# A change to a kernel

A Trainium2 kernel in raw Bass. Each change is traced through the code before it is run; then its result is given, and at the end why.

## The inputs

From the reference program:

~~~python
kernel_name = 'mk_dlrm_tower_d1_rec_r8_26dc84'
~~~

The reference program's inputs, by name, type and shape:

~~~text
dense_ctx: float32 [512, 16]
ids: int32 [512, 26]
tbl_0: float32 [125000, 32]
tbl_1: float32 [1250, 32]
tbl_2: float32 [12500, 32]
tbl_3: float32 [125000, 32]
tbl_4: float32 [125000, 32]
tbl_5: float32 [12500, 32]
tbl_6: float32 [12500, 32]
tbl_7: float32 [125000, 32]
tbl_8: float32 [12500, 32]
tbl_9: float32 [125000, 32]
tbl_10: float32 [12500, 32]
tbl_11: float32 [125000, 32]
tbl_12: float32 [125000, 32]
tbl_13: float32 [1250, 32]
tbl_14: float32 [1000, 32]
tbl_15: float32 [1250, 32]
tbl_16: float32 [12500, 32]
tbl_17: float32 [12500, 32]
tbl_18: float32 [1250, 32]
tbl_19: float32 [1250, 32]
tbl_20: float32 [1000, 32]
tbl_21: float32 [1000, 32]
tbl_22: float32 [1000, 32]
tbl_23: float32 [1250, 32]
tbl_24: float32 [1250, 32]
tbl_25: float32 [1250, 32]
W_top1: float32 [272, 512]
b_top1: float32 [512]
W_top2: float32 [512, 256]
b_top2: float32 [256]
W_top3: float32 [256, 1]
L0_rec_W1: float32 [128, 26, 26]
L0_rec_b1: float32 [128]
L0_rec_W2: float32 [128, 128, 26]
L0_rec_b2: float32 [128]
~~~

## The kernel

This version passes the check below.

~~~python
import concourse.bass as bass
from concourse import mybir
from contextlib import ExitStack
B, F, K, H = 512, 26, 32, 128
P = 128
TILES = B // P
Q = P // K
CH = P // Q
NA, NB = 14, 12
HA, HB = NA // 2, NB // 2
ONE = F
NF = F + 1
WA, WB = 3, 2
SA, SB = WA + 1, WB + 1
QA, QB = HA * SA, HB * SB + HB // 2
IA, IB = 2 * QA, 2 * QB
PA = IA + HA * HA
PBO = IB + 1 + HB * HB
RB = PBO + NB
CROSS = PA + PBO
PAIRS = CROSS + NB * NA
PK = 64
XA, XB = HA + WA, HB + WB
EB = 2 * XA
EW = EB + 2 * XB
COL_ONE, COL_B = NA, NA + 1
GB = NB // 2
D_IN, M1, M2 = 16, 512, 256
EG = 4
NE = CH // EG
PARTS = ((0, 8), (8, 24))
L1_AT = 2
BANK = 512
def pair_columns():
    half_a = [(x, (x + s - WA) % HA) for s in range(SA) for x in range(HA)]
    half_b = [(x, (x + s) % HB) for s in range(SB) for x in range(HB)] + [(x, x + SB) for x in range(HB // 2)]
    shifted = lambda pairs, f: [(x + f, y + f) for x, y in pairs]
    across = lambda f, n: [(f + x, f + n + y) for x in range(n) for y in range(n)]
    a = half_a + shifted(half_a, HA) + across(0, HA)
    b = shifted(half_b, NA) + shifted(half_b, NA + HB) + [(ONE, ONE)] + across(NA, HB)
    return a + b + [(a, NA + b) for b in range(NB) for a in range(NA)]
def build(nc, ids, tables, w1_xy, w1_yx, w2, b2, dense, wt1, bt1, wt2, bt2, wt3, ident_in, out):
    fp32, i32 = mybir.dt.float32, mybir.dt.int32
    ALU, ACT = mybir.AluOpType, mybir.ActivationFunctionType
    ctx = ExitStack()
    with ctx:
        def sb(name, shape, dt=fp32):
            return ctx.enter_context(nc.sbuf_tensor(name, shape, dt))
        def sem(name):
            return ctx.enter_context(nc.semaphore(name))
        idx = sb("idx", [P, TILES, F], i32)
        rows = sb("rows", [P, F, K])
        ex = sb("ex", [P, CH, EW])
        bd = sb("bd", [P, CH, Q, NF])
        prod = sb("prod", [P, CH, PA + RB])
        TA = sb("TA", [PA, 1 + NB, P])
        TB = sb("TB", [RB, NA + 1, P])
        PTA = sb("PTA", [PK + IA, HA, P])
        PTB = sb("PTB", [PK + IB + 1, HB, P])
        gram = sb("gram", [GB * NA, 2, P])
        w1a = sb("w1a", [H, PAIRS])
        w1b = sb("w1b", [H, PAIRS])
        w1s = sb("w1s", [H, PAIRS])
        w2s = sb("w2s", [H, F, H])
        Fw = sb("Fw", [H, F, CROSS])
        Fa = sb("Fa", [H, 2 * XA, NB, 2 * XA])
        Fb = sb("Fb", [H, 2 * XB, 2 * XB, NA])
        Fa1 = sb("Fa1", [H, XA, XA, HA])
        Fa2 = sb("Fa2", [H, XA, HA, XA])
        Fb1 = sb("Fb1", [H, XB, XB, HB])
        Fb2 = sb("Fb2", [H, XB, HB, XB])
        wA = sb("wA", [PA, NB, H])
        wB = sb("wB", [PBO, NA, H])
        wPA = sb("wPA", [PK + IA, HA, H])
        wPB = sb("wPB", [PK + IB + 1, HB, H])
        v1 = sb("v1", [P, 4, H])
        ident = sb("identity", [P, P])
        b2s = sb("b2s", [H, 1])
        b2k = sb("b2k", [H, 1])
        den = sb("den", [D_IN, B])
        t1 = sb("t1", [P, 3, M1])
        t2 = sb("t2", [P, M1 // P, M2])
        t3 = sb("t3", [P, M2 // P])
        c1 = sb("c1", [P, M1 // P])
        c2 = sb("c2", [P, M2 // P])
        Z = sb("Z", [P, 2, P])
        hd = sb("hd", [P, M1 // P, B])
        h1 = sb("h1", [P, M1 // P, P])
        h2 = sb("h2", [P, M2 // P, P])
        Y = sb("Y", [1, B])
        scrap = sb("scrap", [1, 1])
        ps = [ctx.enter_context(nc.psum_tensor(f"ps{i}", [P, BANK], fp32)) for i in range(8)]
        psA, psB = ps[0:2], ps[2:4]
        psZ = ps[5], ps[4]
        psH1, psH2 = ps[6:8]
        psY = psH2[0:1, M2:M2 + P]
        psV = ps[3]
        ids_in, pairs_in, ident_in_sb = sem("ids_in"), sem("pairs_in"), sem("identity_in")
        W2_CUTS = ((NA, NA + 4), (NA + 4, F), (0, NA // 2), (NA // 2, NA))
        w2_in = [sem(f"w2_part{n}_in") for n in range(len(W2_CUTS))]
        top_in = sem("top_in")
        a_rows, b_rows = sem("a_rows_gathered"), sem("b_rows_gathered")
        a_taken, b_taken = sem("a_rows_transposed"), sem("b_rows_transposed")
        b2_in, b2_ready = sem("b2_in"), sem("b2_ready")
        cleared, ones_set, gap_set = sem("cleared"), sem("ones_set"), sem("gaps_set")
        w1_sum, w1_ready = sem("w1_summed"), sem("w1_ready")
        f_done = sem("f_in_psum")
        f_kept = [sem("f_in_sbuf_by_act"), sem("f_in_sbuf_by_dve")]
        tr_done = sem("transposed_in_psum")
        tr_kept = [sem("transposed_in_sbuf_by_act"), sem("transposed_in_sbuf_by_dve")]
        v_done, v_kept = sem("z1_weights_in_psum"), sem("z1_weights_in_sbuf")
        a_wrapped, b_wrapped = sem("a_fields_repeated"), sem("b_fields_repeated")
        bd_a, bd_b = sem("a_fields_in_block_diagonal"), sem("b_fields_in_block_diagonal")
        a_prods, b_prods = sem("a_products_ready"), sem("b_products_ready")
        hd_done, hd_kept, h1_sum = sem("dense_part_in_psum"), sem("dense_part_in_sbuf"), sem("h1_summed")
        a_mom_done, b_mom_done = sem("a_moments_in_psum"), sem("b_moments_in_psum")
        a_mom_kept, b_mom_kept = sem("a_moments_in_sbuf"), sem("b_moments_in_sbuf")
        a1_a2_copies, fold_copies, fold_step = sem("a1_a2_copies"), sem("fold_copies"), sem("fold_step")
        inner_folded, w_folded = sem("inner_weights_folded"), sem("mixed_weights_folded")
        gram_in = sem("gram_in")
        z_done, z_kept = sem("z_in_psum"), sem("z_in_sbuf")
        h1_done, h1_kept = sem("h1_in_psum"), sem("h1_in_sbuf")
        h2_done, h2_kept = sem("h2_in_psum"), sem("h2_in_sbuf")
        y_done, y_kept = sem("y_in_psum"), sem("y_in_sbuf")
        out_done = sem("out_written")
        by_dve = [n % 2 == 1 and n < 14 for n in range(F)]
        taken = lambda n: sum(d == by_dve[n] for d in by_dve[:n + 1])
        f_order = list(range(NA, F)) + list(range(NA))
        def in_banks(slots):
            return [slots[i:i + 4] for i in range(0, len(slots), 4)]
        early = in_banks([("PB", j) for j in range(NA, F)]) + in_banks([("PA", j) for j in range(NA)])
        late = in_banks([("A", j) for j in range(NA, F)]) + in_banks([("B", j) for j in range(NA)])
        banks = early + late
        weights_by_dve = [n >= len(early) and (n - len(early)) % 2 == 1 for n in range(len(banks))]
        weights_taken = lambda n: sum(d == weights_by_dve[n] for d in weights_by_dve[:n + 1])
        block = ctx.enter_context(nc.Block())
        def view(tensor, start, steps):
            base = tensor[:]
            return bass.AP(base.tensor, base.offset + start, [list(base.ap[0])] + ([[s, n] for s, n in steps if n > 1] or [[1, 1]]))
        def diagonal(copy, q, first, width, lo, n, col):
            part = slice(q * K, (q + 1) * K)
            src = ex[part, :, first:first + 2 * width].rearrange("p c (u f) -> p c u f", u=2)[:, :, :, lo:lo + n]
            return copy(bd[part, :, q, col:col + 2 * n].rearrange("p c (u f) -> p c u f", u=2), src)
        def take_f(copy, n):
            j, bank = f_order[n], ps[n % 8]
            copy(Fw[:, j, :], bank[:, 0:CROSS])
            if j < NA:
                mixed = bank[:, CROSS:PAIRS].rearrange("h (b u a) -> h b u a", b=NB, u=2)
                to = Fa[:, j // HA * XA + WA + j % HA].rearrange("h b (u a) -> h b u a", u=2)
                copy(to[:, :, :, 0:WA], mixed[:, :, :, HA - WA:])
                return copy(to[:, :, :, WA:], mixed)
            j -= NA
            mixed = bank[:, CROSS:PAIRS].rearrange("h (u b a) -> h u b a", u=2, a=NA)
            to = Fb[:, j // HB * XB + j % HB].rearrange("h (u b) a -> h u b a", u=2)
            copy(to[:, :, HB:, :], mixed[:, :, 0:WB, :])
            return copy(to[:, :, 0:HB, :], mixed)
        def take_moments(copy, kind, k):
            def put(dst, rows, start, n, col):
                src = (psA if kind == "A" else psB)[k % 2][0:rows, 0:EG * Q * NF]
                return copy(dst[start:start + rows].rearrange("p j (q c) -> p c q j", q=Q)[:, k * EG:(k + 1) * EG],
                            src.rearrange("p (c q j) -> p c q j", c=EG, q=Q)[:, :, :, col:col + n])
            if kind == "A":
                put(TA, PA, 0, 1 + NB, COL_ONE)
                put(PTA, IA, 0, HA, 0)
                return put(PTA, IA, PK, HA, HA)
            put(TB, RB, 0, NA + 1, 0)
            put(PTB, IB + 1, 0, HB, COL_B)
            return put(PTB, IB + 1, PK, HB, COL_B + HB)
        def take_weights(copy, n):
            src = ps[4 + n % 4][:].rearrange("p (s h) -> p s h", h=H)
            runs = []
            for s, (kind, j) in enumerate(banks[n]):
                if kind == "A":
                    place = (wA, 0, PA, j - NA)
                elif kind == "B":
                    place = (wB, 0, PBO, j)
                elif kind == "PA":
                    place = (wPA, j // HA * PK, IA, j % HA)
                else:
                    place = (wPB, (j - NA) // HB * PK, IB + 1, (j - NA) % HB)
                if runs and runs[-1][1][:3] == place[:3]:
                    runs[-1][2] += 1
                else:
                    runs.append([s, place, 1])
            for s, (dst, start, rows, at), count in runs:
                i = copy(dst[start:start + rows, at:at + count, :], src[0:rows, s:s + count, :])
            return i
        @block.sync
        def _(sp):
            sp.dma_start(idx[:], ids.rearrange("(t p) f -> p t f", p=P)).then_inc(ids_in, 16)
            for n, (lo, hi) in enumerate(W2_CUTS):
                sp.dma_start(w2s[:, lo:hi, :], w2[:, lo:hi, :]).then_inc(w2_in[n], 16)
            sp.dma_start(t1[:, 0:2, :], wt1[0:2 * P, :].rearrange("(s p) n -> p s n", p=P)).then_inc(top_in, 16)
            sp.dma_start(t1[0:D_IN, 2, :], wt1[2 * P:2 * P + D_IN, :]).then_inc(top_in, 16)
            sp.dma_start(t2[:], wt2.rearrange("(s p) n -> p s n", p=P)).then_inc(top_in, 16)
            sp.dma_start(t3[:], wt3).then_inc(top_in, 16)
            sp.dma_start(c1[:], bt1).then_inc(top_in, 16)
            sp.dma_start(c2[:], bt2).then_inc(top_in, 16)
            sp.dma_start(den[:], dense).then_inc(top_in, 16)
            with sp.Fori(NE, NE * TILES + 1, NE) as count:
                sp.wait_ge(b_mom_kept, count)
                sp.wait_ge(z_kept, count)
                for b in range(NB):
                    sp.dma_start(gram[b % GB * NA:(b % GB + 1) * NA, b // GB, :],
                                 TB[PBO + b:PBO + b + 1, 0:NA, :]).then_inc(gram_in, 16)
            sp.wait_ge(y_kept, TILES)
            sp.dma_start(out, Y[:]).then_inc(out_done, 16)
            sp.wait_ge(out_done, 16)
        @block.gpsimd
        def _(pool):
            for t in (PTA, PTB):
                nc.gpsimd.memset(t[32:PK], 0.0).then_inc(gap_set, 1)
            pool.wait_ge(ids_in, 16)
            for t in range(TILES):
                for f in range(F):
                    if t > 0 and f == 0:
                        pool.wait_ge(a_taken, t)
                    if t > 0 and f == NA:
                        pool.wait_ge(b_taken, t)
                    nc.gpsimd.indirect_dma_start(
                        rows[:, f, :], None, tables[f],
                        bass.IndirectOffsetOnAxis(ap=idx[:, t, f:f + 1], axis=0),
                    ).then_inc(a_rows if f < NA else b_rows, 16)
        @block.vector
        def _(dve):
            nc.vector.memset(bd[:], 0.0).then_inc(cleared, 1)
            dve.wait_ge(pairs_in, 32)
            nc.vector.tensor_tensor(w1s[:], w1a[:], w1b[:], ALU.add).then_inc(w1_sum, 1)
            dve.wait_ge(w1_sum, 1)
            for c, step, n in ((WA * HA, QA, HA), (PA, QB, HB), (PA + IB, 1, 1)):
                for_both = [(step, 2), (1, n)] if n > 1 else [(1, 1)]
                nc.vector.tensor_copy(view(w1s, c, for_both), view(w1a, c, for_both)).then_inc(w1_ready, 1)
            nc.vector.memset(prod[:, :, PA + IB:PA + IB + 1], 1.0).then_inc(ones_set, 1)
            dve.wait_ge(cleared, 1)
            for q in range(Q):
                nc.vector.memset(bd[q * K:(q + 1) * K, :, q, COL_ONE:COL_ONE + 1], 1.0).then_inc(ones_set, 1)
            for t in (wPA, wPB):
                nc.vector.memset(t[32:PK], 0.0).then_inc(ones_set, 1)
            for n in range(F):
                if by_dve[n]:
                    dve.wait_ge(f_done, n + 1)
                    take_f(nc.vector.tensor_copy, n).then_inc(f_kept[1], 1)
            dve.wait_ge(b2_in, 16)
            nc.vector.tensor_scalar(b2k[:], b2s[:], float(K), None, ALU.mult).then_inc(b2_ready, 1)
            def circle(c0, chunks, col, e0, wrap, shifts, n):
                return nc.vector.tensor_tensor(
                    view(prod, c0 * (PA + RB) + col, [(PA + RB, chunks), (n, shifts), (1, n)]),
                    view(ex, c0 * EW + e0, [(EW, chunks), (0, shifts), (1, n)]),
                    view(ex, c0 * EW + e0 - wrap, [(EW, chunks), (1, shifts), (1, n)]), ALU.mult)
            def across(c0, chunks, col, e0, e1, n):
                return nc.vector.tensor_tensor(
                    view(prod, c0 * (PA + RB) + col, [(PA + RB, chunks), (n, n), (1, n)]),
                    view(ex, c0 * EW + e0, [(EW, chunks), (1, n), (0, n)]),
                    view(ex, c0 * EW + e1, [(EW, chunks), (0, n), (1, n)]), ALU.mult)
            def halves(lo, hi, width):
                first = 0 if width == XA else EB
                return ex[:, :, first:first + 2 * width].rearrange("p c (u f) -> p c u f", u=2)[:, :, :, lo:hi]
            def arrive_a(t):
                dve.wait_ge(a_rows, 16 * NA * t + 16 * NA)
                for u in range(2):
                    i = nc.vector.transpose(ex[:, :, u * XA + WA:(u + 1) * XA].rearrange("p c f -> p f c"),
                                            rows[:, u * HA:(u + 1) * HA, :])
                i.then_inc(a_taken, 1)
            def part_a(t, used):
                dve.wait_ge(a_taken, t + 1)
                nc.vector.tensor_copy(halves(0, WA, XA), halves(HA, XA, XA)).then_inc(a_wrapped, 1)
                if used is not None:
                    dve.wait_ge(b_mom_done, used)
                for q in range(Q):
                    diagonal(nc.vector.tensor_copy, q, 0, XA, WA, HA, 0).then_inc(bd_a, 1)
                across(0, CH, IA, WA, XA + WA, HA)
                dve.wait_ge(a_wrapped, t + 1)
                for u in range(2):
                    i = circle(0, CH, u * QA, u * XA + WA, WA, SA, HA)
                i.then_inc(a_prods, 1)
            def part_b(t):
                dve.wait_ge(b_rows, 16 * NB * t + 16 * NB)
                for u in range(2):
                    i = nc.vector.transpose(ex[:, :, EB + u * XB:EB + u * XB + HB].rearrange("p c f -> p f c"),
                                            rows[:, NA + u * HB:NA + (u + 1) * HB, :])
                i.then_inc(b_taken, 1)
                dve.wait_ge(b_taken, t + 1)
                nc.vector.tensor_copy(halves(HB, XB, XB), halves(0, WB, XB)).then_inc(b_wrapped, 1)
                dve.wait_ge(b_wrapped, t + 1)
                for c0, chunks in PARTS:
                    c = slice(c0, c0 + chunks)
                    nc.vector.tensor_copy(prod[:, c, PA + PBO:PA + RB].rearrange("p c (u f) -> p c u f", u=2),
                                          halves(0, HB, XB)[:, c])
                    across(c0, chunks, PA + IB + 1, EB, EB + XB, HB)
                    for u in range(2):
                        e0, col = EB + u * XB, PA + u * QB
                        circle(c0, chunks, col, e0, 0, SB, HB)
                        i = nc.vector.tensor_tensor(
                            prod[:, c0:c0 + chunks, col + SB * HB:col + QB], ex[:, c0:c0 + chunks, e0:e0 + SB],
                            ex[:, c0:c0 + chunks, e0 + SB:e0 + HB], ALU.mult)
                    i.then_inc(b_prods, 1)
                dve.wait_ge(bd_a, Q * t + Q)
                dve.wait_ge(bd_b, Q * t + Q)
                dve.wait_ge(a_prods, t + 1)
                dve.wait_ge(b_prods, len(PARTS) * t + len(PARTS))
            def first_layer(t):
                dve.wait_ge(h1_done, t + 1)
                nc.vector.tensor_tensor(h1[:], psH1[:].rearrange("p (m n) -> p m n", n=P),
                                        hd[:, :, bass.ds(t * P, P)], ALU.add).then_inc(h1_sum, 1)
                dve.wait_ge(h1_sum, t + 1)
                nc.vector.tensor_scalar(h1[:], h1[:], 0.0, None, ALU.max).then_inc(h1_kept, 1)
            def add(to, steps, source, start, source_steps):
                dst = view(Fw, to, steps)
                return nc.vector.tensor_tensor(dst, dst, view(source, start, source_steps), ALU.add)
            def fold_a(base, n_j, source, start, sj, sx, sy, second):
                full = SA - second
                at, shift = (WA * sx, sy) if not second else (WA * sy, sx)
                return add(base, [(CROSS, n_j), (HA, full), (1, HA)],
                           source, start + at, [(sj, n_j), (shift, full), (sx + sy, HA)])
            def fold_b(base, n_j, source, start, sj, sx, sy, second):
                shift = sy if second else sx
                add(base + second * HB, [(CROSS, n_j), (HB, SB - second), (1, HB)],
                    source, start + second * shift, [(sj, n_j), (shift, SB - second), (sx + sy, HB)])
                return add(base + SB * HB, [(CROSS, n_j), (1, HB // 2)],
                           source, start + SB * shift, [(sj, n_j), (sx + sy, HB // 2)])
            by_half = lambda t, n: t[:].rearrange("h (u j) b a -> h u j (b a)", u=2)
            AJ, BJ = NB * 2 * XA, 2 * XB * NA
            def fold_inside_b(second):
                fold_b((NA + HB) * CROSS + PA, HB, Fb1, 0, 1, XB * HB, HB, second)
                return fold_b(NA * CROSS + PA + QB, HB, Fb2, 0, XB, HB * XB, 1, second)
            def fold_inside_a(second):
                fold_a(HA * CROSS, HA, Fa1, 0, 1, XA * HA, HA, second)
                return fold_a(QA, HA, Fa2, 0, XA, HA * XA, 1, second)
            def fold_mixed_a(second):
                for u in range(2):
                    fold_a(NA * CROSS + u * QA, NB, Fa, u * XA * (AJ + 1), 2 * XA, AJ, 1, second)
                first, other = ((1, HA), (AJ, HA)) if second else ((AJ, HA), (1, HA))
                return add(NA * CROSS + IA, [(CROSS, NB), (HA, HA), (1, HA)], Fa,
                           (XA + WA) * AJ + WA if second else WA * AJ + XA + WA, [(2 * XA, NB), first, other])
            def fold_mixed_b(second):
                for u in range(2):
                    fold_b(PA + u * QB, NA, Fb, u * XB * (BJ + NA), 1, BJ, NA, second)
                first, other = ((NA, HB), (BJ, HB)) if second else ((BJ, HB), (NA, HB))
                return add(PA + IB + 1, [(CROSS, NA), (HB, HB), (1, HB)], Fb,
                           XB * BJ if second else XB * NA, [(1, NA), first, other])
            dve.wait_ge(f_kept[0], sum(not d for d in by_dve[:NB]))
            dve.wait_ge(f_kept[1], sum(by_dve[:NB]))
            nc.vector.tensor_copy(by_half(Fb, XB)[:, :, HB:XB], by_half(Fb, XB)[:, :, 0:WB])
            b_across = Fw[:, NA:F, PA + IB + 1:CROSS]
            for u, to in enumerate((Fb1, Fb2)):
                src = b_across[:, u * HB:(u + 1) * HB].rearrange("h j (x y) -> h j x y", y=HB)
                nc.vector.tensor_copy(to[:, 0:HB, 0:HB, 0:HB], src)
                if u == 0:
                    nc.vector.tensor_copy(to[:, 0:HB, HB:XB, :], src[:, :, 0:WB, :])
                else:
                    nc.vector.tensor_copy(to[:, 0:HB, :, HB:XB], src[:, :, :, 0:WB])
                i = nc.vector.tensor_copy(to[:, HB:XB, 0:HB, 0:HB], src[:, 0:WB])
            i.then_inc(fold_copies, 1)
            dve.wait_ge(fold_copies, 1)
            fold_inside_b(0).then_inc(fold_step, 1)
            dve.wait_ge(fold_step, 1)
            fold_inside_b(1).then_inc(inner_folded, 1)
            arrive_a(0)
            part_a(0, None)
            dve.wait_ge(f_kept[0], F - sum(by_dve))
            dve.wait_ge(f_kept[1], sum(by_dve))
            nc.vector.tensor_copy(by_half(Fa, XA)[:, :, 0:WA], by_half(Fa, XA)[:, :, HA:XA]).then_inc(fold_copies, 1)
            fold_mixed_b(0)
            dve.wait_ge(a1_a2_copies, 1)
            fold_inside_a(0).then_inc(fold_step, 1)
            dve.wait_ge(fold_copies, 2)
            dve.wait_ge(fold_step, 2)
            fold_inside_a(1).then_inc(inner_folded, 1)
            fold_mixed_a(0).then_inc(fold_step, 1)
            def take_b_moments(k, count):
                dve.wait_ge(b_mom_done, count)
                take_moments(nc.vector.tensor_copy, "B", k).then_inc(b_mom_kept, 1)
            part_b(0)
            dve.wait_ge(fold_step, 3)
            for k in range(NE):
                take_b_moments(k, k + 1)
                if k == 0:
                    fold_mixed_a(1)
                if k == 1:
                    fold_mixed_b(1).then_inc(w_folded, 1)
            arrive_a(1)
            for n in range(len(banks)):
                if weights_by_dve[n]:
                    dve.wait_ge(tr_done, n + 1)
                    take_weights(nc.vector.tensor_copy, n).then_inc(tr_kept[1], 1)
            part_a(1, NE)
            part_b(1)
            for k in range(NE):
                take_b_moments(k, NE + k + 1)
                if k == L1_AT + 1:
                    first_layer(0)
            with dve.Fori(2, TILES) as t:
                arrive_a(t)
                part_a(t, NE * t)
                part_b(t)
                for k in range(NE):
                    take_b_moments(k, NE * t + (k + 1))
                    if k == L1_AT + 1:
                        first_layer(t - 1)
            first_layer(TILES - 1)
        @block.scalar
        def _(act):
            act.dma_start(w1a[:], w1_xy).then_inc(pairs_in, 16)
            act.dma_start(w1b[:], w1_yx).then_inc(pairs_in, 16)
            act.dma_start(ident[:], ident_in).then_inc(ident_in_sb, 16)
            act.dma_start(b2s[:], b2).then_inc(b2_in, 16)
            for n in range(F):
                if not by_dve[n]:
                    act.wait_ge(f_done, n + 1)
                    take_f(nc.scalar.copy, n).then_inc(f_kept[0], 1)
            act.wait_ge(f_kept[1], sum(by_dve))
            act.wait_ge(f_kept[0], F - sum(by_dve))
            for u, to in enumerate((Fa1, Fa2)):
                src = Fw[:, u * HA:(u + 1) * HA, IA:PA].rearrange("h j (x y) -> h j x y", y=HA)
                main = to[:, :, WA:, :] if u == 0 else to[:, :, :, WA:]
                nc.scalar.copy(main[:, WA:], src)
                if u == 0:
                    nc.scalar.copy(to[:, WA:, 0:WA, :], src[:, :, HA - WA:, :])
                else:
                    nc.scalar.copy(to[:, WA:, :, 0:WA], src[:, :, :, HA - WA:])
                i = nc.scalar.copy(main[:, 0:WA], src[:, HA - WA:])
            i.then_inc(a1_a2_copies, 1)
            act.wait_ge(v_done, 1)
            for s, n in enumerate((PA, PBO, GB * NA, GB * NA)):
                i = nc.scalar.copy(v1[0:n, s, :], psV[0:n, s * H:(s + 1) * H])
            i.then_inc(v_kept, 1)
            def take_a_moments(k, count):
                act.wait_ge(a_mom_done, count)
                take_moments(nc.scalar.copy, "A", k).then_inc(a_mom_kept, 1)
            def take_z(s, count):
                act.wait_ge(z_done, count)
                nc.scalar.activation(Z[:, s, :], psZ[s][:, 0:P], ACT.Identity,
                                     bias=b2k[:] if s else 0.0).then_inc(z_kept, NE // 2)
            def take_h2(t):
                act.wait_ge(h2_done, t + 1)
                for m in range(M2 // P):
                    i = nc.scalar.activation(h2[:, m, :], psH2[:, m * P:(m + 1) * P], ACT.Relu, bias=c2[:, m:m + 1])
                i.then_inc(h2_kept, 1)
            def take_y(t):
                act.wait_ge(y_done, t + 1)
                nc.scalar.copy(Y[:, bass.ds(t * P, P)], psY).then_inc(y_kept, 1)
            def take_weights_of(group):
                for n in group:
                    if not weights_by_dve[n]:
                        act.wait_ge(tr_done, n + 1)
                        take_weights(nc.scalar.copy, n).then_inc(tr_kept[0], 1)
            def diagonal_b(t):
                act.wait_ge(b_taken, t + 1)
                for q in range(Q):
                    diagonal(nc.scalar.copy, q, EB, XB, 0, HB, COL_B).then_inc(bd_b, 1)
            act.wait_ge(ones_set, 1 + Q + 2)
            take_weights_of(range(len(early)))
            act.wait_ge(top_in, 7 * 16)
            for m in range(M1 // P):
                act.wait_ge(hd_done, m + 1)
                nc.scalar.activation(hd[:, m, :], ps[4 + m][:], ACT.Identity, bias=c1[:, m:m + 1]).then_inc(hd_kept, 1)
            act.wait_ge(gap_set, 2)
            act.wait_ge(cleared, 1)
            act.wait_ge(v_kept, 1)
            nc.scalar.copy(scrap[:], v1[0:1, 0, 0:1]).then_inc(z_kept, NE)
            diagonal_b(0)
            for k in range(NE):
                take_a_moments(k, k + 1)
            take_weights_of(range(len(early), len(banks)))
            act.wait_ge(b2_ready, 1)
            take_z(1, 1)
            take_z(0, 2)
            with act.Fori(0, TILES - 1) as t:
                diagonal_b(t + 1)
                for k in range(NE):
                    take_a_moments(k, NE * t + (NE + k + 1))
                take_h2(t)
                take_z(1, 2 * t + 3)
                take_y(t)
                take_z(0, 2 * t + 4)
            take_h2(TILES - 1)
            take_y(TILES - 1)
        @block.tensor
        def _(pe):
            pe.wait_ge(w1_ready, 3)
            for n, j in enumerate(f_order):
                for m, (lo, hi) in enumerate(W2_CUTS):
                    if j == lo:
                        pe.wait_ge(w2_in[m], 16)
                if n >= 8:
                    pe.wait_ge(f_kept[by_dve[n - 8]], taken(n - 8))
                nc.tensor.matmul(ps[n % 8][:, 0:PAIRS], w2s[:, j, :], w1s[:],
                                 start=True, stop=True).then_inc(f_done, 1)
            pe.wait_ge(ident_in_sb, 16)
            pe.wait_ge(f_kept[0], F - sum(by_dve))
            pe.wait_ge(f_kept[1], sum(by_dve))
            for s, (c, n) in enumerate(((0, PA), (PA, PBO), (CROSS, GB * NA), (CROSS + GB * NA, GB * NA))):
                i = nc.tensor.transpose(psV[0:n, s * H:(s + 1) * H], w1s[:, c:c + n], ident[:])
            i.then_inc(v_done, 1)
            def moments(k, tile, reuse):
                if k == 0:
                    pe.wait_ge(bd_a, Q * tile + Q)
                    pe.wait_ge(bd_b, Q * tile + Q)
                    pe.wait_ge(a_prods, tile + 1)
                for n, (c0, _) in enumerate(PARTS):
                    if k * EG == c0:
                        pe.wait_ge(b_prods, len(PARTS) * tile + (n + 1))
                for bank, col, n, done, kept in ((psA[k % 2], 0, PA, a_mom_done, a_mom_kept),
                                                 (psB[k % 2], PA, RB, b_mom_done, b_mom_kept)):
                    if reuse is not None:
                        pe.wait_ge(kept, reuse)
                    for e in range(EG):
                        c = k * EG + e
                        i = nc.tensor.matmul(bank[0:n, e * Q * NF:(e + 1) * Q * NF], prod[:, c, col:col + n],
                                             bd[:, c, :, :], start=True, stop=True)
                    i.then_inc(done, 1)
            def z2_layer(t):
                pe.wait_ge(a_mom_kept, NE * t + NE)
                pe.wait_ge(b_mom_kept, NE * t + NE)
                pe.wait_ge(z_kept, NE * t + NE)
                terms = ([(wA[:, j, :], TA[:, 1 + j, :]) for j in range(NB)] +
                         [(wB[:, j, :], TB[0:PBO, j, :]) for j in range(NA)] +
                         [(wPA[:, j, :], PTA[:, j, :]) for j in range(HA)] +
                         [(wPB[:, j, :], PTB[:, j, :]) for j in range(HB)])
                for n, (w, x) in enumerate(terms):
                    i = nc.tensor.matmul(psZ[1][:, 0:P], w, x, start=(n == 0), stop=(n == len(terms) - 1))
                i.then_inc(z_done, 1)
            def z1_layer(t):
                nc.tensor.matmul(psZ[0][:, 0:P], v1[0:PA, 0, :], TA[:, 0, :], start=True, stop=False)
                nc.tensor.matmul(psZ[0][:, 0:P], v1[0:PBO, 1, :], TB[0:PBO, NA, :], start=False, stop=False)
                pe.wait_ge(gram_in, 16 * NB * t + 16 * NB)
                for s in range(2):
                    i = nc.tensor.matmul(psZ[0][:, 0:P], v1[0:GB * NA, 2 + s, :], gram[:, s, :],
                                         start=False, stop=(s == 1))
                i.then_inc(z_done, 1)
            def layer1(t):
                pe.wait_ge(z_kept, NE * t + 2 * NE)
                for m in range(M1 // P):
                    o, cols = psH1[:, m * P:(m + 1) * P], slice(m * P, (m + 1) * P)
                    nc.tensor.matmul(o, t1[:, 1, cols], Z[:, 1, :], start=True, stop=False)
                    i = nc.tensor.matmul(o, t1[:, 0, cols], Z[:, 0, :], start=False, stop=True)
                i.then_inc(h1_done, 1)
            def layer2(t):
                pe.wait_ge(h1_kept, t + 1)
                for m in range(M2 // P):
                    for s in range(M1 // P):
                        i = nc.tensor.matmul(psH2[:, m * P:(m + 1) * P], t2[:, s, m * P:(m + 1) * P], h1[:, s, :],
                                             start=(s == 0), stop=(s == M1 // P - 1))
                i.then_inc(h2_done, 1)
            def layer3(t):
                pe.wait_ge(h2_kept, t + 1)
                for s in range(M2 // P):
                    i = nc.tensor.matmul(psY, t3[:, s:s + 1], h2[:, s, :], start=(s == 0), stop=(s == M2 // P - 1))
                i.then_inc(y_done, 1)
            def transpose_weights(group):
                for n in group:
                    if n >= 4:
                        pe.wait_ge(tr_kept[weights_by_dve[n - 4]], weights_taken(n - 4))
                    for s, (kind, j) in enumerate(banks[n]):
                        c, m = {"A": (0, PA), "B": (PA, PBO), "PA": (0, IA), "PB": (PA, IB + 1)}[kind]
                        i = nc.tensor.transpose(ps[4 + n % 4][0:m, s * H:(s + 1) * H], Fw[:, j, c:c + m], ident[:])
                    i.then_inc(tr_done, 1)
            in_b = len(in_banks(range(NB)))
            pe.wait_ge(inner_folded, 1)
            transpose_weights(range(in_b))
            pe.wait_ge(inner_folded, 2)
            transpose_weights(range(in_b, len(early)))
            pe.wait_ge(tr_kept[0], len(early))
            pe.wait_ge(top_in, 7 * 16)
            for m in range(M1 // P):
                nc.tensor.matmul(ps[4 + m][:], t1[0:D_IN, 2, m * P:(m + 1) * P], den[:],
                                 start=True, stop=True).then_inc(hd_done, 1)
            pe.wait_ge(v_kept, 1)
            pe.wait_ge(ones_set, 1 + Q + 2)
            for k in range(NE):
                moments(k, 0, k - 1 if k >= 2 else None)
            pe.wait_ge(w_folded, 1)
            pe.wait_ge(hd_kept, M1 // P)
            transpose_weights(range(len(early), len(banks)))
            for kept, by in ((tr_kept[0], False), (tr_kept[1], True)):
                pe.wait_ge(kept, sum(d == by for d in weights_by_dve))
            z2_layer(0)
            z1_layer(0)
            with pe.Fori(0, TILES - 1) as t:
                for k in range(NE):
                    moments(k, t + 1, NE * t + (NE + max(0, k - 1)))
                    if k == L1_AT:
                        layer1(t)
                layer2(t)
                z2_layer(t + 1)
                layer3(t)
                z1_layer(t + 1)
            layer1(TILES - 1)
            layer2(TILES - 1)
            layer3(TILES - 1)
def kernel(**inputs):
    import numpy as np
    import concourse.bacc as bacc
    from concourse.bass_utils import run_bass_kernel_spmd
    a = {k: np.asarray(v) for k, v in inputs.items()}
    w1, b1 = a["L0_rec_W1"], a["L0_rec_b1"]
    padded = np.zeros((H, NF, NF), w1.dtype)
    padded[:, :F, :F] = w1
    padded[:, F, F] = b1
    x, y = np.array(pair_columns()).T
    arrays = {
        "ids": np.ascontiguousarray(a["ids"]),
        "w1_xy": np.ascontiguousarray(padded[:, x, y]),
        "w1_yx": np.ascontiguousarray(padded[:, y, x]),
        "w2": np.ascontiguousarray(a["L0_rec_W2"].transpose(1, 2, 0)),
        "b2": np.ascontiguousarray(a["L0_rec_b2"].reshape(H, 1)),
        "dense": np.ascontiguousarray(a["dense_ctx"].T),
        "wt1": np.ascontiguousarray(a["W_top1"]),
        "bt1": np.ascontiguousarray(a["b_top1"].reshape(M1 // P, P).T),
        "wt2": np.ascontiguousarray(a["W_top2"]),
        "bt2": np.ascontiguousarray(a["b_top2"].reshape(M2 // P, P).T),
        "wt3": np.ascontiguousarray(a["W_top3"].reshape(M2 // P, P).T),
        "ident": np.eye(P, dtype=np.float32),
    }
    for f in range(F):
        arrays[f"tbl_{f}"] = np.ascontiguousarray(a[f"tbl_{f}"])
    nc = bacc.Bacc("TRN2", target_bir_lowering=False, num_devices=1)
    ap = {n: nc.dram_tensor(n, v.shape, mybir.dt.from_np(v.dtype), kind="ExternalInput").ap() for n, v in arrays.items()}
    out = nc.dram_tensor("y", (1, B), mybir.dt.float32, kind="ExternalOutput").ap()
    build(nc, ap["ids"], [ap[f"tbl_{f}"] for f in range(F)], ap["w1_xy"], ap["w1_yx"], ap["w2"], ap["b2"],
          ap["dense"], ap["wt1"], ap["bt1"], ap["wt2"], ap["bt2"], ap["wt3"], ap["ident"], out)
    r = run_bass_kernel_spmd(nc, [arrays], core_ids=[0])
    return r.results[0]["y"].reshape(B, 1)
~~~

## The check

Each version is built for the chip and then run in the instruction-level simulator with its race detector on. The run must end, and the outputs must be finite and agree with the reference within bounds. A version can fail by a data race, a semaphore race, a deadlock, NaN or inf, wrong values, a read of memory that it has not written, or a refusal by the build. The simulator fills memory that was never written with NaN and refuses most reads of bytes that still belong to an earlier tile. The race detector takes semaphore waits and drains, with what follows from them, as order. Queue order serves between TensorE's matmuls and transposes, except in the row-tile case below; on another engine it does not order a compute instruction's write after an earlier compute instruction's read, whatever the distance. It also counts as data races, when nothing orders them, two engines on one PSUM bank and 32-partition quadrant, reads included; two matmuls from different row tiles of one tiling mode into one bank and quadrant; and two Pool instructions in which different Q7 cores both read or both write the same 16 partitions, the cores being counted from each operand's start partition. A wait on an engine's compute instruction covers its earlier compute instructions. Most reads of SBUF or PSUM bytes last written under another tensor's name are refused, padding included.

## Change 1, to the kernel above

~~~diff
--- before.py
+++ after.py
@@ -282,6 +282,8 @@
                 dve.wait_ge(b_taken, t + 1)
                 nc.vector.tensor_copy(halves(HB, XB, XB), halves(0, WB, XB)).then_inc(b_wrapped, 1)
                 dve.wait_ge(b_wrapped, t + 1)
+                for q in range(Q):
+                    diagonal(nc.vector.tensor_copy, q, EB, XB, 0, HB, COL_B).then_inc(bd_b, 1)
                 for c0, chunks in PARTS:
                     c = slice(c0, c0 + chunks)
                     nc.vector.tensor_copy(prod[:, c, PA + PBO:PA + RB].rearrange("p c (u f) -> p c u f", u=2),
@@ -372,6 +374,7 @@
                 take_moments(nc.vector.tensor_copy, "B", k).then_inc(b_mom_kept, 1)
             part_b(0)
             dve.wait_ge(fold_step, 3)
+            dve.wait_ge(gap_set, 2)
             for k in range(NE):
                 take_b_moments(k, k + 1)
                 if k == 0:
@@ -424,6 +427,10 @@
             for s, n in enumerate((PA, PBO, GB * NA, GB * NA)):
                 i = nc.scalar.copy(v1[0:n, s, :], psV[0:n, s * H:(s + 1) * H])
             i.then_inc(v_kept, 1)
+            act.wait_ge(top_in, 7 * 16)
+            for m in range(M1 // P):
+                act.wait_ge(hd_done, m + 1)
+                nc.scalar.activation(hd[:, m, :], ps[4 + m][:], ACT.Identity, bias=c1[:, m:m + 1]).then_inc(hd_kept, 1)
             def take_a_moments(k, count):
                 act.wait_ge(a_mom_done, count)
                 take_moments(nc.scalar.copy, "A", k).then_inc(a_mom_kept, 1)
@@ -444,21 +451,12 @@
                     if not weights_by_dve[n]:
                         act.wait_ge(tr_done, n + 1)
                         take_weights(nc.scalar.copy, n).then_inc(tr_kept[0], 1)
-            def diagonal_b(t):
-                act.wait_ge(b_taken, t + 1)
-                for q in range(Q):
-                    diagonal(nc.scalar.copy, q, EB, XB, 0, HB, COL_B).then_inc(bd_b, 1)
             act.wait_ge(ones_set, 1 + Q + 2)
             take_weights_of(range(len(early)))
-            act.wait_ge(top_in, 7 * 16)
-            for m in range(M1 // P):
-                act.wait_ge(hd_done, m + 1)
-                nc.scalar.activation(hd[:, m, :], ps[4 + m][:], ACT.Identity, bias=c1[:, m:m + 1]).then_inc(hd_kept, 1)
             act.wait_ge(gap_set, 2)
             act.wait_ge(cleared, 1)
             act.wait_ge(v_kept, 1)
             nc.scalar.copy(scrap[:], v1[0:1, 0, 0:1]).then_inc(z_kept, NE)
-            diagonal_b(0)
             for k in range(NE):
                 take_a_moments(k, k + 1)
             take_weights_of(range(len(early), len(banks)))
@@ -466,7 +464,6 @@
             take_z(1, 1)
             take_z(0, 2)
             with act.Fori(0, TILES - 1) as t:
-                diagonal_b(t + 1)
                 for k in range(NE):
                     take_a_moments(k, NE * t + (NE + k + 1))
                 take_h2(t)
@@ -492,6 +489,10 @@
             for s, (c, n) in enumerate(((0, PA), (PA, PBO), (CROSS, GB * NA), (CROSS + GB * NA, GB * NA))):
                 i = nc.tensor.transpose(psV[0:n, s * H:(s + 1) * H], w1s[:, c:c + n], ident[:])
             i.then_inc(v_done, 1)
+            pe.wait_ge(top_in, 7 * 16)
+            for m in range(M1 // P):
+                nc.tensor.matmul(ps[4 + m][:], t1[0:D_IN, 2, m * P:(m + 1) * P], den[:],
+                                 start=True, stop=True).then_inc(hd_done, 1)
             def moments(k, tile, reuse):
                 if k == 0:
                     pe.wait_ge(bd_a, Q * tile + Q)
@@ -549,7 +550,9 @@
                 i.then_inc(y_done, 1)
             def transpose_weights(group):
                 for n in group:
-                    if n >= 4:
+                    if n < 4:
+                        pe.wait_ge(hd_kept, n + 1)
+                    else:
                         pe.wait_ge(tr_kept[weights_by_dve[n - 4]], weights_taken(n - 4))
                     for s, (kind, j) in enumerate(banks[n]):
                         c, m = {"A": (0, PA), "B": (PA, PBO), "PA": (0, IA), "PB": (PA, IB + 1)}[kind]
@@ -560,17 +563,11 @@
             transpose_weights(range(in_b))
             pe.wait_ge(inner_folded, 2)
             transpose_weights(range(in_b, len(early)))
-            pe.wait_ge(tr_kept[0], len(early))
-            pe.wait_ge(top_in, 7 * 16)
-            for m in range(M1 // P):
-                nc.tensor.matmul(ps[4 + m][:], t1[0:D_IN, 2, m * P:(m + 1) * P], den[:],
-                                 start=True, stop=True).then_inc(hd_done, 1)
             pe.wait_ge(v_kept, 1)
             pe.wait_ge(ones_set, 1 + Q + 2)
             for k in range(NE):
                 moments(k, 0, k - 1 if k >= 2 else None)
             pe.wait_ge(w_folded, 1)
-            pe.wait_ge(hd_kept, M1 // P)
             transpose_weights(range(len(early), len(banks)))
             for kept, by in ((tr_kept[0], False), (tr_kept[1], True)):
                 pe.wait_ge(kept, sum(d == by for d in weights_by_dve))
~~~

### Trace

1. The hunks, in order.
- `part_b` gains four DVE `diagonal(...)` copies: `ex` to `bd`, `bd_b`.
- Before tile 0's B moments DVE gains `dve.wait_ge(gap_set, 2)`.
- ACT's `hd` activations (`ps[4..7]`, `c1`, `top_in`, `hd_done`, `hd_kept`) move right behind `v_kept`.
- ACT loses `diagonal_b`, its two calls, and its `b_taken` wait.
- PE's four dense matmuls move behind `v_done`.
- `transpose_weights` waits `hd_kept >= n + 1` for n < 4.
- PE loses `tr_kept[0] >= len(early)` and the later `hd_kept` wait.

2. Constants: Q=4, CH=32, NE=8, TILES=4, HA=7, HB=6, QA=28, QB=21, IA=56, IB=42, XA=10, XB=8, EB=20, EW=36, COL_B=15. `early` has 3+4=7 banks, `late` 3+4=7, and in_b=3.

3. Does the DVE diagonal read finished `ex`? It follows `dve.wait_ge(b_taken, t + 1)`, incremented by the second B transpose, and a wait on an engine's compute instruction covers its earlier compute instructions. It reads offsets 0..5 of each half. The wrap copy writes 6..7, so there is no overlap. Each write is `bd[32q:32q+32, :, q, 15:27]`; A takes 0..13 and the ones take 14. The zeroing memset is closed by `dve.wait_ge(cleared, 1)` earlier on DVE.

4. Is the operand legal? It has 32 partitions starting at 0, 32, 64 or 96, with free dims 24... corrected: free dims are CH=32, 2, 6. That is the same rank as the A diagonal DVE already performs, SBUF to SBUF in fp32, with one tensor input.

5. May DVE overwrite `bd` while PE reads the previous tile? Tile 1 runs `part_a(1, NE)` first, with `b_mom_done >= 8`. That increment is on the last B matmul of k=7, covering all tile-0 `bd` reads. Inside the loop, t=2 waits 16 and t=3 waits 24, always before `part_b(t)`. Tile 0 has no earlier reader.

6. Can the next B transpose overwrite `ex` under the diagonal's reads? The end of `part_b` still has `dve.wait_ge(bd_b, Q * t + Q)`: 4, 8, 12, 16. Four increments per tile, all by DVE, meet those counts exactly. PE's `bd_b` waits of 4 to 16 see the same counts. One engine increments, so the semaphore cannot be met by differing increments.

7. What did ACT's `bd_b` carry transitively? First, the Pool memsets of `PTA` and `PTB` rows 32..63. `take_b_moments` writes `PTB` rows 0..42, overlapping 32..42. Formerly ACT's `gap_set` wait reached DVE through `bd_b`; now DVE itself waits `gap_set >= 2` before k=0. ACT keeps its own wait before writing `PTA`. PE inherits both through `a_mom_kept` and `b_mom_kept` before `z2_layer(0)`, so the zero gap rows are ordered for it too.

8. Second, `ps[3]`: ACT reads `psV`, later PE writes `psB[1]` and DVE reads it. PE keeps `pe.wait_ge(v_kept, 1)` before `moments`, and DVE arrives through `b_mom_done`. No two engines meet on that bank.

9. Third, ACT state for the loop. ACT's writes to `TA`/`PTA` for tile t+1 wait `a_mom_done`, from PE moments issued after `z1_layer(t)`; the increment covers the tile-t readers. DVE's `TB` writes wait `b_mom_done`, from PE matmuls after the `gram_in` wait, so the gram DMAs have read `TB`. For `psY`, `layer2(t+1)` follows `layer1(t+1)`, whose wait `z_kept >= NE*(t+1)+16` comes after `take_y(t)` on ACT. None needs the removed `b_taken` wait.

10. The moved dense matmuls write `ps[4]`..`ps[7]`. Are F readers finished? The last F uses are n=20..23. PE waits both full `f_kept` counts before the psV transposes, hence before these. `t1` and `den` are complete at `top_in >= 112`, seven DMAs of 16, each issued by SP with nothing in front that waits. The operands start at partition 0 with K=16, a smaller row tile than the neighbouring full-K work, so queue order alone might not serve in a shared bank. The F matmuls are ordered by `f_kept`. The transposes behind use `ps[4+n]` and wait `hd_kept >= n+1`, after the ACT read, itself after `hd_done`. Every neighbour in those banks is thus semaphore-ordered.

11. ACT reading `ps[4]` while PE writes `ps[5]` touches different banks. The Trainium skill's PSUM page puts collisions at bank × quadrant, so this is clean. For n=0: transpose into `ps[4]` after `hd_kept` 1. For n=3: `ps[7]` after 4. For n=4: `ps[4]` after `tr_kept[0] >= 1`. For n=6: after 3.

12. Is the removed `tr_kept[0] >= 7` missed? Moments touch only `ps[0..3]`. Late n=7 goes to `ps[7]` and waits `tr_kept[0] >= 4`, the take of n=3. n=8, 9, 10 wait 5, 6, 7. Then n=11 waits the ACT take of 7 and n=12 the DVE take of 8. `z2_layer(0)` follows full counts of both. The dropped late `hd_kept >= 4` is implied by n=3's wait.

13. DVE's first mixed folds may run beside early transposes. PB reads `Fw[j>=14, PA:PA+43]`; `fold_mixed_a` writes columns below PA there. PA reads `Fw[j<14, 0:56]`; `fold_mixed_b` writes from PA upwards. These are disjoint bytes. `inner_folded` still orders the inner folds.

14. Does DVE read a finished `hd`? `first_layer(0)` waits `h1_done`; layer1 waits `z_kept >= 16`, from ACT behind its `hd` activations. `c1` is covered by ACT's `top_in` wait.

15. Can the new order deadlock? Behind the psV transposes, PE's dense matmuls wait only for `top_in`. ACT then produces `hd_kept`, having passed `v_done` already. The first transposes need `inner_folded` 1, which DVE gives before `part_a`. `inner_folded` 2 needs `a1_a2_copies`, earlier on ACT than both moved blocks. The early takes need `ones_set` 7, given by DVE at the start. `part_b` now waits only on its own copies and no longer on ACT. The tile-0 moments then feed ACT and DVE alternately, as the `k - 1` reuse requires. No cycle appears.

16. Arithmetic and operands are unchanged, so values should hold. The riskiest new accesses are DVE's earlier freedom to write `PTB`, closed by `dve.wait_ge(gap_set, 2)`, and the reuse of `ps[4..7]`, closed by `pe.wait_ge(hd_kept, n + 1)`. No fault was found; the forecast is a pass.

Verdict before the run: it passes the check (chance of passing: 95 in 100).

### Result

The version passed the check.

## Why change 1 passed

A near version failed with a data race:

~~~text
RaceCondition: Single-core race (core 0)
WRITE(PTB) without proper synchronization with prior op WRITE(PTB) which is Pool instruction #6, but this WRITE is only synchronized with Pool instructions through #4.
Prior Instruction I-91 :  PL Memset out=[dt.float32@PTB_set+24576:[[768, 32], [1, 768]]] mode=Const constant=0  update:S[gaps_set]++1
Current Instruction I-537 : DVE TensorCopy out=[dt.float32@PTB_set:[[768, 43], [1, 4], [32, 4], [128, 6]]] in=[dt.float32@ps2_set+15:[[512, 43], [27, 16], [1, 6]]] 
~~~

From that version to this one:

~~~diff
--- before.py
+++ after.py
@@ -375,4 +375,5 @@
             part_b(0)
             dve.wait_ge(fold_step, 3)
+            dve.wait_ge(gap_set, 2)
             for k in range(NE):
                 take_b_moments(k, k + 1)
~~~

The weakest place is the ordering that left with ACT's `diagonal_b`. Pool zeroes rows 32..63 of `PTA` and `PTB`; DVE's `take_b_moments` then writes rows 0..42 of `PTB`, so rows 32..42 are written by both engines. In the passing kernel ACT ran `act.wait_ge(gap_set, 2)` before `diagonal_b(0)`, and its `bd_b` increments carried that order to DVE through the wait at the end of `part_b`. Now DVE makes those increments itself, so they carry nothing from Pool. The added `dve.wait_ge(gap_set, 2)` before `take_b_moments(0, 1)` restores the order.

The near version lacks only that line. Its message names exactly this pair: the Pool memset I-91 with `update:S[gaps_set]++1`, against DVE's TensorCopy I-537 of 43 partitions into `PTB`, ordered only through Pool #4 while the memset is #6. The deciding rule comes from the check and the message: writes on two engines need a semaphore path, and time elapsed is no such path.

The other moved work is closed too. The dense matmuls in `ps[4]` to `ps[7]` follow both full `f_kept` waits, and the transposes of the first four entries of `banks` wait `hd_kept >= n + 1`. `bd` is rewritten only after `part_a` has waited `b_mom_done`. How the near version behaves on a chip is not run.

The trace in hindsight. The forecast was right. Step 7 decided it: it found that `bd_b` had carried the Pool memsets to DVE, gave the overlap as rows 32..42, and named the new `gap_set` wait, the very pair the near version's message prints. Step 15 has one false phrase: "`part_b` now waits only on its own copies". It also waits `b_rows`, which Pool's gathers increment; at tile 0 that is 16 * 12 = 192. Those gathers wait for nothing from ACT, so no cycle follows. Step 10's doubt whether queue order serves for the K=16 matmuls is closed in the code by `f_kept` and `hd_kept`, and the pass agrees. No step rested on left-out lines.

To carry over. When work that signals a semaphore moves from one engine to the engine that waits on it, list every wait the old engine had passed before signalling, and check that each one still reaches the later writes, initial memsets of padding rows included.
